# A change to a kernel

A Trainium2 kernel in raw Bass. Each change is traced through the code before it is run; then its result is given, and at the end why.

## The inputs

From the reference program:

~~~python
kernel_name = 'mk_gnn_preln_d1_gnn_r8_f757e2'
_drawn_inputs = setup_inputs
def setup_inputs(seed: int=0):
    np.random.seed(seed)
    _w = jnp.asarray
    def _rec_inputs():
        import jax
        import jax.numpy as jnp
        _gk = jax.random.key(seed)
        x = -0.0005121 + 1.001 * jax.random.normal(jax.random.fold_in(_gk, 1), (6250, 64), jnp.float32)
        src = jax.random.randint(jax.random.fold_in(_gk, 2), (200000,), 0, 6250, jnp.int32)
        dst = jax.random.randint(jax.random.fold_in(_gk, 3), (200000,), 0, 6250, jnp.int32)
        _o = jnp.argsort(dst, stable=True)
        src = src[_o]
        dst = dst[_o]
        node_vec = jax.random.uniform(jax.random.fold_in(_gk, 12), (6250,), jnp.float32, 0.0, 0.999957)
        return (x, src, dst, node_vec)
    x, src, dst, node_vec = _rec_inputs()
    def _L0_gnn_setup():
        import jax, jax.numpy as jnp
        import numpy as np
        N_NODES = 6250
        N_EDGES = 50000
        D_IN = 64
        D_OUT = 64
        G_HID = 128
        F_HID = 64
        HEADS = 4
        NEG_SLOPE = 0.2
        def _lrelu(v):
            return jnp.where(v >= 0, v, NEG_SLOPE * v)
        key = jax.random.key(seed)
        ks = jax.random.split(key, 8)
        x = jax.random.normal(ks[0], (N_NODES, D_IN), dtype=jnp.float32)
        edge_index = jax.random.randint(ks[1], (2, N_EDGES), 0, N_NODES, dtype=jnp.int64)
        pos = jax.random.uniform(ks[2], (N_NODES,), dtype=jnp.float32)
        s = 0.05
        gate_w1 = jax.random.normal(ks[3], (HEADS, F_HID, 2 * D_IN), dtype=jnp.float32) * s
        gate_w2 = jax.random.normal(ks[4], (HEADS, 1, F_HID), dtype=jnp.float32) * s
        msg_w1 = jax.random.normal(ks[5], (HEADS, G_HID, 2 * D_IN), dtype=jnp.float32) * s
        msg_w2 = jax.random.normal(ks[6], (HEADS, D_OUT, G_HID), dtype=jnp.float32) * s
        return {'x': x, 'edge_index': edge_index, 'pos': pos, 'gate_w1': gate_w1, 'gate_w2': gate_w2, 'msg_w1': msg_w1, 'msg_w2': msg_w2}
    _L0_gnn_all = _L0_gnn_setup()
    _L0_gnn_in = {k: v for k, v in _L0_gnn_all.items() if k in ('gate_w1', 'gate_w2', 'msg_w1', 'msg_w2')}
    del _L0_gnn_all
    return {'x': x, 'src': src, 'dst': dst, 'node_vec': node_vec, 'L0_gnn_gate_w1': _L0_gnn_in['gate_w1'], 'L0_gnn_gate_w2': _L0_gnn_in['gate_w2'], 'L0_gnn_msg_w1': _L0_gnn_in['msg_w1'], 'L0_gnn_msg_w2': _L0_gnn_in['msg_w2']}
def setup_inputs(seed=0):
    import zlib
    import numpy as np
    out = dict(_drawn_inputs(seed))
    spreads = {}
    factors = {}
    for name, (base, spread) in spreads.items():
        noise = np.random.default_rng([zlib.crc32(name.encode()), seed]).standard_normal(out[name].shape)
        drawn = base * np.exp(spread * noise) if base else spread * noise
        out[name] = jnp.asarray(drawn.astype(out[name].dtype))
    for name, factor in factors.items():
        out[name] = (out[name] * factor).astype(out[name].dtype)
    return out
~~~

## The kernel

This version passes the check below. Parts that the changes do not touch are left out, as marked.

~~~python
from contextlib import ExitStack
import concourse.bass as bass
from concourse import mybir
F32 = mybir.dt.float32
F16 = mybir.dt.float16
F32R = mybir.dt.float32r
BF16 = mybir.dt.bfloat16
I32 = mybir.dt.int32
ALU = mybir.AluOpType
ACT = mybir.ActivationFunctionType
AX = mybir.AxisListType
RMAX = bass.bass_isa.ReduceOp.max
P = 128
NEG_SLOPE = 0.2
EPS = 1e-5
GROUP = 256
TILES = GROUP // P
# ... lines 18 to 24 stand in the diff
    E = src.shape[0]
    HEADS, G_HID, _ = msg_w1.shape
    F_HID = gate_w1.shape[1]
    assert D == 64 and G_HID == P and F_HID == 64 and HEADS == 4
    BLOCKS = -(-N // P)
    LAST = N - (BLOCKS - 1) * P
# ... lines 31 to 39 stand in the diff
    GROUPS += -GROUPS % SLOTS
# ... lines 41 to 49 stand in the diff
    VALS = HEADS * D
# ... lines 51 to 59 stand in the diff
    place_d = nc.dram_tensor("place_d", [TC * P, P], BF16).ap()
    place_flat = place_d.rearrange("t p -> (t p)")
    node_d = nc.dram_tensor("node_d", [BUCKETS * P, HROW], F32).ap()
    with ExitStack() as ctx:
        def sb(name, shape, dt):
            return ctx.enter_context(nc.sbuf_tensor(name, shape, dt))
        def ps(name, shape, dt=F32):
            return ctx.enter_context(nc.psum_tensor(name, shape, dt))
        def sem(name):
            return ctx.enter_context(nc.semaphore(name))
        ident = sb("ident", [P, P], F32)
        ident_h = sb("ident_h", [P, P], F16)
# ... lines 72 to 77 stand in the diff
        iota_group = sb("iota_group", [P, GROUPS], F32)
        xs = sb("xs", [P, BLOCKS, D], F32)
# ... lines 80 to 84 left out
        w1 = sb("w1", [P, HID_CHUNKS, P], F32)
# ... lines 86 to 102 left out
        work = acc[:, :, :].rearrange("p b r -> p (b r)")[:, 0:8 * NJ].rearrange("p (k j) -> p k j", j=NJ)
        h32 = work[:, 6:8, :].rearrange("p k j -> p (k j)")[:, 0:BLOCKS * D].rearrange("p (b d) -> p b d", d=D)
        mask = sb("mask", [P, NJ], BF16)
        src_i, blk_i, rank_p, rank_t = (work[:, k, :].bitcast(I32) for k in range(4))
        cum, rank, picked = work[:, 4, :], work[:, 5, :], work[:, 6:8, :]
# ... lines 108 to 137 stand in the diff
        stage_addr = sb("stage_addr", [P, 2, BATCH], I32)
        skey = sb("skey", [P, T], I32)
        sdst = sb("sdst", [P, T], I32)
        splace = sb("splace", [P, T], F32)
        splace_b = sb("splace_b", [P, TC * P], BF16)
        place_t = sb("place_t", [P, TC, P], BF16)
# ... lines 144 to 160 left out
        empty = skey[:, 3 * BLOCKS * HEADS:(3 * HEADS + 1) * BLOCKS].bitcast(F32)
# ... lines 162 to 168 stand in the diff
        ps_w = [ps_a[c][:, 0, :].rearrange("p (a e) -> p a e", a=2) for c in range(PAIRS)]
        s_const = sem("s_const")
# ... lines 171 to 187 left out
        s_sign = sem("s_sign")
# ... lines 189 to 199 left out
        s_staged = sem("s_staged")
        s_seen = sem("s_seen")
        s_scat = [sem(f"s_scat{u}") for u in range(2)]
        s_latep = sem("s_latep")
        s_lstaged = sem("s_lstaged")
        s_late = [sem(f"s_late{u}") for u in range(2)]
        s_moved = sem("s_moved")
        s_summed = sem("s_summed")
        s_tally = sem("s_tally")
        s_skey = sem("s_skey")
        s_place = sem("s_place")
        s_pt = sem("s_pt")
        s_ptc = sem("s_ptc")
        s_pout = sem("s_pout")
# ... lines 214 to 234 left out
        s_clear = sem("s_clear")
# ... lines 236 to 242 stand in the diff
        def _(sp):
            sp.wait_ge(s_pre, 2)
            sp.dma_start(src_i[0:FULL, :], src[0:FULL * NJ].rearrange("(p j) -> p j", j=NJ)).then_inc(s_ein, 16)
            sp.dma_start(src_i[FULL:FULL + 1, 0:REST], src[FULL * NJ:E].rearrange("(p j) -> p j", p=1)).then_inc(s_ein, 16)
            sp.dma_start(dst_i[0:FULL, :], dst[0:FULL * NJ].rearrange("(p j) -> p j", j=NJ)).then_inc(s_ein, 16)
# ... lines 248 to 257 left out
            sp.dma_start(w1[:, 2:2 + HEADS, :], msg_w1.rearrange("h f e -> f h e")).then_inc(s_win, 16)
            for h in range(HEADS):
                sp.dma_start(w2[(h % 2) * D:(h % 2 + 1) * D, h // 2, :], msg_w2[h, :, :]).then_inc(s_win, 16)
            sp.dma_start(key_d, skey[:, :]).then_inc(s_pad, 16)
            sp.wait_ge(s_node, 1)
# ... lines 263 to 273 stand in the diff
                blk = sp.value_load(blk_row[0:1, bass.ds(g, 1)], min_val=0, max_val=BLOCKS)
                if not (isinstance(g, int) and g < SLOTS):
                    sp.wait_ge(s_x, g - SLOTS + 1)
                    sp.wait_ge(s_pick, g - SLOTS + 1)
                sp.dma_start(hblk[:, u, :], node_d[bass.ds(blk * P, P), 0:D]).then_inc(s_in[u], 16)
                sp.dma_start(place_bc[:, u, :],
                             place_flat[bass.ds(g * GROUP, GROUP)].rearrange("(o n) -> o n", o=1)
# ... lines 281 to 302 stand in the diff
            sp.dma_start(out[(BLOCKS - 1) * P:N, :], xc[0:LAST, BLOCKS - 1, :]).then_inc(s_out, 16)
            sp.wait_ge(s_out, 32)
        @block.gpsimd
        def _(pool):
            pool.memset(ident[:, :], 0.0).then_inc(s_const, 1)
# ... lines 308 to 312 left out
            pool.iota(iota_group[:, :], pattern=[[1, GROUPS]], base=0, channel_multiplier=0,
                      allow_small_or_imprecise_dtypes=True).then_inc(s_const, 1)
            pool.wait_ge(s_const, 5)
            pool.affine_select(out=ident[:, :], in_=ident[:, :], compare_op=ALU.not_equal, fill=1.0,
                               base=0, pattern=[[-1, P]], channel_multiplier=1).then_inc(s_const, 1)
# ... lines 318 to 335 stand in the diff
            def add_picked(b, u):
# ... lines 337 to 354 left out
            with pool.Fori(0, NJ_EARLY // (2 * BATCH)) as j:
                for u in range(2):
# ... lines 357 to 365 stand in the diff
            pool.wait_ge(s_place, 1)
            pool.wait_ge(s_nout, 16)
            def gather(g, i, u):
# ... lines 369 to 376 left out
                for t in range(TILES):
                    pool.indirect_dma_start(
                        out=rows[:, u, t, :], out_offset=None, in_=node_d,
                        in_offset=bass.IndirectOffsetOnAxis(ap=idx[:, u, t:t + 1], axis=0)).then_inc(s_rows[u], 16)
            def weigh(g, s):
                pool.wait_ge(s_wgt, g + 1)
                pool.tensor_tensor(vals[:, s, :, 0:VALS].rearrange("p t (h d) -> p t h d", d=D),
# ... lines 384 to 390 stand in the diff
                        if not first:
# ... lines 392 to 412 stand in the diff
            for h in range(HEADS):
# ... lines 414 to 428 stand in the diff
            signs(0, True)
# ... lines 430 to 460 left out
            def step(g, u, late, left=3, done=2):
                s = u % 2
                if done > 1:
                    high(g - 2, s)
                if left > 2:
                    copy_feat(g + 2, (u + 2) % 3)
                if left > 1:
                    relu(g + 1, 1 - s, 0)
                if done > 0:
                    exponentials(g - 1, 1 - s)
                if left > 1:
                    relu(g + 1, 1 - s, 1)
                    relu(g + 1, 1 - s, 2)
                if late and done > 0:
                    leaving(g - 1, 1 - s)
                act.wait_ge(s_l2, g + 1)
                if not (isinstance(g, int) and g < 1):
                    act.wait_ge(s_beta, g)
                act.activation(scaled[:, :, :], ps_b[:, :, 0:VALS + HEADS], ACT.Copy,
                               scale=NEG_SLOPE).then_inc(s_scaled, 1)
            def run(begin, end, late):
                g = begin * SLOTS
                copy_feat(g, 0)
                copy_feat(g + 1, 1)
                for c in range(PAIRS):
                    relu(g, 0, c)
                for u in range(SLOTS):
                    step(g + u, u, late, done=u)
                with act.Fori(begin + 1, end - 1) as i:
                    for u in range(SLOTS):
                        step(i * SLOTS + u, u, late)
                for u in range(SLOTS):
                    step((end - 1) * SLOTS + u, u, late, left=SLOTS - u)
                if late:
                    leaving(end * SLOTS - 1, 1)
                high(end * SLOTS - 2, 0)
# ... lines 497 to 504 stand in the diff
            def link(ins):
                chain[0] += 1
                ins.then_inc(s_v, 1)
                dve.wait_ge(s_v, chain[0])
# ... lines 509 to 579 left out
            dve.tensor_tensor(w2_lo[:, :], w2t[:, :], w2_hi[:, :], ALU.subtract).then_inc(s_wcopy, 1)
# ... lines 581 to 625 stand in the diff
            dve.tensor_copy(blk_row[:, GROUPS // 2:GROUPS], ps_a_flat[1][:, 0:GROUPS // 2]).then_inc(s_blkrow, 1)
# ... lines 627 to 631 left out
            def early_places(b, u):
# ... lines 633 to 640 left out
                dve.tensor_tensor_scan(cums[u], ones_b[:, 0:NJ_EARLY], masks[u], cur[:, 0:1],
                                       ALU.mult, ALU.add).then_inc(s_cum, 1)
                dve.tensor_scalar(bucket[:, :], bucket[:, :], 1.0, None, ALU.add).then_inc(s_first, 1)
# ... lines 644 to 652 stand in the diff
            with dve.Fori(2, BUCKETS // 2) as b2:
                for u in range(2):
# ... lines 655 to 672 stand in the diff
                link(dve.tensor_scalar(rank_t[:, a:b], rank_i[:, a:b], 7, None, ALU.logical_shift_right))
                link(dve.scalar_tensor_tensor(rank_i[:, a:b], rank_p[:, a:b], float(T), rank_t[:, a:b],
                                              ALU.mult, ALU.add))
# ... lines 676 to 705 stand in the diff
                    dve.wait_ge(s_x, g - 1)
# ... lines 707 to 734 left out
            def low(g, s):
# ... lines 736 to 738 left out
                dve.tensor_tensor(vals_lo[:, s, :, :], vals[:, s, :, :], vals_hi[:, s, :, :].bitcast(F32),
                                  ALU.subtract).then_inc(s_vals, 1)
            def leaving(g, s):
                if not (isinstance(g, int) and g < 2):
                    dve.wait_ge(s_seg, g - 1)
# ... lines 744 to 753 stand in the diff
                    dve.wait_ge(s_weighed, g - 1)
# ... lines 755 to 767 stand in the diff
                    compare(g + 3, i + (u + 3) // SLOTS, (u + 3) % SLOTS)
                if done > 2:
                    add_up(g - 3, blk)
                if done > 1:
                    low(g - 2, s)
                if done > 0 and not late:
                    leaving(g - 1, 1 - s)
                if left > 1:
                    relu_low(g + 1, 1 - s, 0)
                if done > 0:
                    weights(g - 1, 1 - s, (u - 1) % SLOTS)
                    if late:
                        weigh(g - 1, 1 - s)
# ... lines 781 to 802 stand in the diff
                add_up(g - 2, blks[0])
                low(g - 1, 0)
                if not late:
                    leaving(g, 1)
                weights(g, 1, SLOTS - 1)
                if late:
                    weigh(g, 1)
# ... lines 810 to 819 stand in the diff
            sums = acc[:, 0:BLOCKS, VALS:VALS + HEADS]
# ... lines 821 to 837 left out
        def _(pe):
# ... lines 839 to 846 left out
            for k in range(2):
                last = pe.transpose(ps_x[:, 0, k * P:(k + 1) * P], w2[:, k, :], ident[:, :])
# ... lines 849 to 853 left out
            for k in range(2):
                last = pe.matmul(ps_b[:, 0, VALS:VALS + HEADS], w1[:, k, :],
# ... lines 856 to 875 stand in the diff
                pe.wait_ge(s_rows[u], (i + 1) * 32)
                if not (isinstance(g, int) and g < 1):
                    pe.wait_ge(s_feat, g)
                for part in range(2):
                    cols = slice(part * D, (part + 1) * D)
                    pe.matmul(ps_x[0:D, part, :], hblk[:, u, :].bitcast(F16)[:, cols], pick[:, u % 2, :], start=True, stop=True)
                    for t in range(TILES):
                        last = pe.matmul(ps_x[D:P, part, t * P:(t + 1) * P], rows[:, u, t, 0:D].bitcast(F16)[:, cols], ident_h[:, :],
# ... lines 884 to 935 left out
            def step(i, u, left=3, done=2):
                g = i * SLOTS + u
                if left > 2:
                    features(g + 2, i + (u + 2) // SLOTS, (u + 2) % SLOTS)
                if left > 1:
                    layer1(g + 1, (u + 1) % 3)
# ... lines 942 to 948 stand in the diff
                layer1(g, 0)
                for u in range(SLOTS):
                    step(begin, u, done=u)
# ... lines 952 to 969 stand in the diff
# ... lines 970 to 986 left out
~~~

## The check

Each version is built for the chip and then run in the instruction-level simulator with its race detector on. The run must end, and the outputs must be finite and agree with the reference within bounds. A version can fail by a data race, a semaphore race, a deadlock, NaN or inf, wrong values, a read of memory that it has not written, or a refusal by the build. The simulator fills memory that was never written with NaN and refuses most reads of bytes that still belong to an earlier tile.

## Change 1, to the kernel above

~~~diff
--- before.py
+++ after.py
@@ -18,7 +18,7 @@
 SLOTS = 6
 BATCH = 8
 LATE_BATCH = SLOTS
-LATE = 720
+NJ_EARLY = 608
 PAD_KEY = 255
 def gnn_preln_kernel(nc, x, src, dst, node_vec, gate_w1, gate_w2, msg_w1, msg_w2, out):
     N, D = x.shape
@@ -31,9 +31,7 @@
     BUCKETS = BLOCKS + 1
     NJ = -(-E // P)
     NJ += -NJ % (2 * BATCH)
-    LATE_BODIES = LATE // (2 * LATE_BATCH)
-    NJ_LATE = LATE_BODIES * 2 * LATE_BATCH
-    NJ_EARLY = NJ - NJ_LATE
+    NJ_LATE = NJ - NJ_EARLY
     FULL = E // NJ
     REST = E - FULL * NJ
     GROUPS = (P * NJ + BUCKETS * (GROUP - 1)) // GROUP
@@ -41,9 +39,12 @@
     BODIES = GROUPS // SLOTS
     T = GROUPS * TILES
     TC = -(-T // P)
-    EARLY_BODIES = LATE_BODIES + 1
-    T_EARLY = EARLY_BODIES * SLOTS * TILES
-    TC_EARLY = -(-T_EARLY // P)
+    RUN_1 = (P * NJ_EARLY - BUCKETS * (GROUP - 1)) // GROUP // SLOTS
+    COLS_1 = NJ_EARLY + (RUN_1 - 1) * 2 * LATE_BATCH
+    RUN_2 = RUN_1 + (NJ - COLS_1) // (2 * LATE_BATCH) + 1
+    COLS = (0, NJ_EARLY, COLS_1, NJ)
+    RUNS = (0, RUN_1, RUN_2, BODIES)
+    TILE = tuple(r * SLOTS * TILES for r in RUNS)
     SHARED = BUCKETS // 2
     HID_CHUNKS = (HEADS * F_HID + HEADS * G_HID) // P
     PAIRS = HID_CHUNKS // 2
@@ -51,9 +52,10 @@
     VROW = VALS + HEADS + 1
     VCOLS = VROW + VROW % 2
     HROW = D + 1
-    assert EARLY_BODIES * SLOTS <= (P * NJ_EARLY - BUCKETS * (GROUP - 1)) // GROUP
-    assert NJ_EARLY % (2 * BATCH) == 0 and NJ_EARLY // (2 * BATCH) > BUCKETS + 1
-    assert TC_EARLY <= 8 and TC - TC_EARLY + 1 <= 16 and 2 * BUCKETS <= P
+    assert (NJ - COLS_1) % (2 * LATE_BATCH) == 0
+    assert RUN_2 * SLOTS <= (P * COLS_1 - BUCKETS * (GROUP - 1)) // GROUP
+    assert NJ_EARLY % (2 * BATCH) == 0 and NJ_EARLY // (2 * BATCH) > BUCKETS // 2 + 1
+    assert 2 * BUCKETS <= P and all(-(-TILE[r + 1] // P) - TILE[r] // P <= 8 for r in range(3))
     assert FULL == P - 1 and BUCKETS <= F_HID and D * 2 == P
     key_d = nc.dram_tensor("key_d", [P, T], I32).ap()
     key_flat = key_d.rearrange("p (t o) -> (p t) o", o=1)
@@ -72,6 +74,7 @@
         ident_b = sb("ident_b", [P, P], BF16)
         before = sb("before", [P, P], F32)
         steps = sb("steps", [P, P], F32)
+        steps_3 = sb("steps_3", [P, P], F32)
         ones = sb("ones", [P, P], F32)
         iota_row = sb("iota_row", [P, P], F32)
         iota_col = sb("iota_col", [P, 1], F32)
@@ -108,30 +111,35 @@
         masks = [mask[:, 0:NJ_EARLY], work[:, 0, :].bitcast(BF16)[:, 0:NJ_EARLY]]
         cums = [work[:, k, 0:NJ_EARLY] for k in (4, 2)]
         moves = [work[:, k, 0:NJ_EARLY] for k in (1, 3)]
+        moves_2 = [work[:, k, NJ_EARLY:2 * NJ_EARLY] for k in (1, 3)]
+        moved_late = work[:, 1, 0:COLS_1 - NJ_EARLY]
         count_mask = work[:, 3, :].bitcast(BF16)[:, 0:NJ_LATE]
+        past_3 = work[:, 0, 0:GROUPS]
         dst_i = sb("dst_i", [P, NJ], I32)
         blk_b = sb("blk_b", [P, NJ], BF16)
         ones_b = sb("ones_b", [P, NJ], BF16)
         bias = sb("bias", [P, 1], F32)
-        sign_sum = sb("sign_sum", [P, 2, BUCKETS + 1], F32)
-        count = sb("count", [P, 2, BUCKETS], F32)
-        totals = sb("totals", [P, 4, BUCKETS], F32)
+        sign_sum = sb("sign_sum", [P, 3, BUCKETS + 1], F32)
+        count = sb("count", [P, 3, BUCKETS], F32)
         grp_i = sb("grp_i", [P, BUCKETS], I32)
-        full = sb("full", [P, BUCKETS], F32)
-        left = sb("left", [P, BUCKETS], F32)
-        left_at = sb("left_at", [P, BUCKETS], F32)
+        full = sb("full", [P, 2, BUCKETS], F32)
+        groups = sb("groups", [P, BUCKETS], F32)
+        at = sb("at", [P, 3, BUCKETS], F32)
         ends = sb("ends", [P, P], F32)
-        end_full, end_left = ends[:, 0:BUCKETS], ends[:, BUCKETS:2 * BUCKETS]
-        early_tab = sb("early_tab", [P, BUCKETS, 3], F32)
-        late_tab = sb("late_tab", [P, BUCKETS], F32)
+        ends_3 = sb("ends_3", [P, BUCKETS], F32)
+        w1_flat = w1[:, :, :].rearrange("p c e -> p (c e)")
+        totals = w1_flat[:, 0:6 * BUCKETS].rearrange("p (k b) -> p k b", b=BUCKETS)
+        early_tab = w1_flat[:, 6 * BUCKETS:11 * BUCKETS].rearrange("p (b k) -> p b k", k=5)
+        late_tab = w1_flat[:, 11 * BUCKETS:15 * BUCKETS].rearrange("p (b k) -> p b k", k=4)
         end_col = sb("end_col", [P, 1], F32)
+        end_col_3 = sb("end_col_3", [P, 1], F32)
         tmp_b = sb("tmp_b", [P, BUCKETS], F32)
         blk_row = sb("blk_row", [P, GROUPS], I32)
         bucket = sb("bucket", [P, 1], F32)
         bucket_l = sb("bucket_l", [P, 1], F32)
         bucket_c = sb("bucket_c", [P, 1], F32)
-        cur = sb("cur", [P, 3], F32)
-        cur_l = sb("cur_l", [P, 1], F32)
+        cur = sb("cur", [P, 5], F32)
+        cur_l = sb("cur_l", [P, 4], F32)
         sign_out = mask[:, :]
         rank_i = sb("rank_i", [P, NJ], I32)
         stage_key = sb("stage_key", [P, 2, BATCH], I32)
@@ -162,7 +170,8 @@
         ps_a = [ps(f"ps_a{c}", [P, 2, GROUP]) for c in range(PAIRS)]
         ps_x = ps("ps_x", [P, 2, GROUP])
         ps_b = ps("ps_b", [P, TILES, 512])
-        ps_s = ps("ps_s", [P, 512])[:, 0:VCOLS]
+        ps_s_bank = ps("ps_s", [P, 512])
+        ps_s = ps_s_bank[:, 0:VCOLS]
         ps_t = ps("ps_t", [P, 8, P], BF16)
         ps_pos = ps_b[:, 0, 0:64]
         ps_a_flat = [ps_a[c][:, :, :].rearrange("p a g -> p (a g)") for c in range(PAIRS)]
@@ -236,7 +245,7 @@
         s_final = sem("s_final")
         s_out = sem("s_out")
         block = ctx.enter_context(nc.Block())
-        N_CONST = 12
+        N_CONST = 13
         N_XIN = 4
         N_WIN = 6
         @block.sync
@@ -263,11 +272,13 @@
             sp.dma_start(node_d.rearrange("(b p) r -> p b r", p=P), node[:, :, :]).then_inc(s_nout, 16)
             for u in range(2):
                 sp.wait_ge(s_scat[u], 16 * NJ_EARLY // 2)
-            sp.dma_start(skey[:, 0:T_EARLY], key_d[:, 0:T_EARLY]).then_inc(s_skey, 16)
+            sp.dma_start(skey[:, 0:TILE[1]], key_d[:, 0:TILE[1]]).then_inc(s_skey, 16)
             sp.wait_ge(s_ptc, 1)
-            sp.dma_start(place_d[0:TC_EARLY * P, :].rearrange("(a t) p -> t a p", t=P),
-                         place_t[:, 0:TC_EARLY, :]).then_inc(s_pout, 16)
-            sp.wait_ge(s_pout, 16)
+            blocks = -(-TILE[1] // P)
+            sp.dma_start(place_d[0:blocks * P, :].rearrange("(a t) p -> t a p", t=P),
+                         place_t[:, 0:blocks, :]).then_inc(s_pout, 16)
+            places_out = 16
+            sp.wait_ge(s_pout, places_out)
             sp.wait_ge(s_nout, 16)
             sp.wait_ge(s_blkrow, 1)
             def load(g, i, u):
@@ -281,22 +292,24 @@
                              .to_broadcast([P, GROUP])).then_inc(s_in[u], 16)
             for u in range(SLOTS):
                 load(u, 0, u)
-            with sp.Fori(1, EARLY_BODIES) as i:
-                for u in range(SLOTS):
-                    load(i * SLOTS + u, i, u)
-            for u in range(2):
-                sp.wait_ge(s_late[u], 16 * NJ_LATE // 2)
-            sp.dma_start(skey[:, T_EARLY:T], key_d[:, T_EARLY:T]).then_inc(s_skey, 16)
-            sp.wait_ge(s_ptc, 3)
-            if T_EARLY % P:
-                sp.dma_start(place_d[T_EARLY:TC_EARLY * P, :],
-                             place_t[T_EARLY % P:P, TC_EARLY - 1, :]).then_inc(s_pout, 16)
-            sp.dma_start(place_d[TC_EARLY * P:TC * P, :].rearrange("(a t) p -> t a p", t=P),
-                         place_t[:, TC_EARLY:TC, :]).then_inc(s_pout, 16)
-            sp.wait_ge(s_pout, 48 if T_EARLY % P else 32)
-            with sp.Fori(EARLY_BODIES, BODIES) as i:
-                for u in range(SLOTS):
-                    load(i * SLOTS + u, i, u)
+            for r in range(3):
+                with sp.Fori(max(RUNS[r], 1), RUNS[r + 1]) as i:
+                    for u in range(SLOTS):
+                        load(i * SLOTS + u, i, u)
+                if r < 2:
+                    for u in range(2):
+                        sp.wait_ge(s_late[u], (RUNS[r + 1] - 1 - r) * 16 * LATE_BATCH)
+                    a, z = TILE[r + 1:r + 3]
+                    sp.dma_start(skey[:, a:z], key_d[:, a:z]).then_inc(s_skey, 16)
+                    sp.wait_ge(s_ptc, r + 2)
+                    if a % P:
+                        sp.dma_start(place_d[a:a + P - a % P, :], place_t[a % P:P, a // P, :]).then_inc(s_pout, 16)
+                        places_out += 16
+                    k, end = -(-a // P), -(-z // P)
+                    sp.dma_start(place_d[k * P:end * P, :].rearrange("(a t) p -> t a p", t=P),
+                                 place_t[:, k:end, :]).then_inc(s_pout, 16)
+                    places_out += 16
+                    sp.wait_ge(s_pout, places_out)
             sp.wait_ge(s_final, 1)
             sp.dma_start(out[0:(BLOCKS - 1) * P, :].rearrange("(b p) d -> p b d", p=P),
                          xc[:, 0:BLOCKS - 1, :]).then_inc(s_out, 16)
@@ -318,18 +331,23 @@
             pool.affine_select(out=before[:, :], in_=ones[:, :], compare_op=ALU.is_gt, fill=0.0,
                                base=0, pattern=[[1, P]], channel_multiplier=-1).then_inc(s_const, 1)
             pool.affine_select(out=steps[:, :], in_=ones[:, :], compare_op=ALU.is_gt, fill=0.0,
-                               base=2 * BUCKETS - 1, pattern=[[0, P]], channel_multiplier=-1).then_inc(s_const, 1)
-            pool.wait_ge(s_const, 8)
+                               base=2 * BUCKETS, pattern=[[0, P]], channel_multiplier=-1).then_inc(s_const, 1)
+            pool.affine_select(out=steps_3[:, :], in_=ones[:, :], compare_op=ALU.is_gt, fill=0.0,
+                               base=BLOCKS, pattern=[[0, P]], channel_multiplier=-1).then_inc(s_const, 1)
+            pool.wait_ge(s_const, 9)
             pool.tensor_copy(ident_h[:, :], ident[:, :]).then_inc(s_const, 1)
             pool.tensor_copy(ident_b[:, :], ident[:, :]).then_inc(s_const, 1)
             pool.memset(rank[:, :], 0.0).then_inc(s_const, 1)
             pool.affine_select(out=steps[:, :], in_=steps[:, :], compare_op=ALU.not_equal, fill=-float(BLOCKS),
                                base=-BLOCKS, pattern=[[0, P]], channel_multiplier=1).then_inc(s_const, 1)
+            pool.wait_ge(s_const, N_CONST - 1)
+            pool.affine_select(out=steps[:, :], in_=steps[:, :], compare_op=ALU.not_equal, fill=-float(BLOCKS),
+                               base=-(BUCKETS + BLOCKS), pattern=[[0, P]], channel_multiplier=1).then_inc(s_const, 1)
             pool.wait_ge(s_wmax, 1)
             pool.partition_all_reduce(w_all[:, :], w_abs[:, :], P, RMAX).then_inc(s_wmaxa, 1)
             pool.wait_ge(s_const, N_CONST)
             def add_places(b, u):
-                pool.wait_ge(s_moved, b + 1)
+                pool.wait_ge(s_moved, 3 * b + 3)
                 pool.tensor_tensor(moves[u], moves[u], cums[u], ALU.add).then_inc(s_summed, 1)
                 if not (isinstance(b, int) and b < 2):
                     add_picked(b - 2, u)
@@ -357,9 +375,9 @@
                     pool.wait_ge(s_staged, j * 4 + (2 * u + 2))
                     pool.sem_inc(s_seen, 1)
                     scatter(u, 0, BATCH, s_scat)
-            def late_scatter(i, u):
+            def late_scatter(n, u):
                 if u % (SLOTS // 2) == 0:
-                    pool.wait_ge(s_lstaged, i * 4 + (2 if u == 0 else 4))
+                    pool.wait_ge(s_lstaged, n * 4 + (2 if u == 0 else 4))
                     pool.sem_inc(s_seen, 1)
                 k = 2 * (u % (SLOTS // 2))
                 scatter(u // (SLOTS // 2), k, k + 2, s_late)
@@ -384,7 +402,7 @@
                                    beta[:, s, :, 0:VALS].rearrange("p t (h d) -> p t h d", d=D),
                                    vals[:, s, :, VALS:VALS + HEADS].unsqueeze(3).to_broadcast([P, TILES, HEADS, D]),
                                    ALU.mult).then_inc(s_weighed, 1)
-            def body(i, late, first=False, last=False):
+            def body(r, i, first=False, last=False):
                 for u in range(SLOTS):
                     g = i * SLOTS + u
                     if u == 0:
@@ -392,21 +410,20 @@
                             gather(g + SLOTS - 1, i, SLOTS - 1)
                     elif not last:
                         gather(g + SLOTS - 1, i + 1, u - 1)
-                    if late:
+                    if r < 2:
                         if not last:
-                            late_scatter(i, u)
+                            late_scatter(i - r, u)
                     else:
                         weigh(g, u % 2)
-            def run(begin, end, late):
+            for r in range(3):
+                begin, end = RUNS[r:r + 2]
+                pool.wait_ge(s_place, 2 * r + 1)
                 for u in range(SLOTS):
                     gather(begin * SLOTS + u, begin, u)
-                body(begin, late, first=True)
+                body(r, begin, first=True)
                 with pool.Fori(begin + 1, end - 1) as i:
-                    body(i, late)
-                body(end - 1, late, last=True)
-            run(0, EARLY_BODIES, True)
-            pool.wait_ge(s_place, 3)
-            run(EARLY_BODIES, BODIES, False)
+                    body(r, i)
+                body(r, end - 1, last=True)
         @block.scalar
         def _(act):
             act.wait_ge(s_pre, 5)
@@ -414,15 +431,15 @@
                 act.dma_start(w2t[(h % 2) * F_HID:(h % 2 + 1) * F_HID,
                                   VALS + h // 2 * HEADS + h:VALS + h // 2 * HEADS + h + 1],
                               gate_w2[h, :, :].rearrange("o f -> f o")).then_inc(s_win, 16)
-            parts = ((0, NJ_EARLY), (NJ_EARLY, NJ))
+            parts = tuple(zip(COLS[:-1], COLS[1:]))
             act.wait_ge(s_blk, 1)
             def signs(b, both):
-                for k, (a, z) in enumerate(parts[0:1 + both]):
+                for k, (a, z) in enumerate(parts if both else parts[0:1]):
                     act.activation(sign_out[:, a:z], blk_b[:, a:z], ACT.Sign, bias=bias[:, 0:1],
                                    accum_out=sign_sum[:, k, bass.ds(b, 1)]).then_inc(s_sign, 1)
             def count_buckets(begin, end, both):
                 with act.Fori(begin, end) as b:
-                    act.wait_ge(s_sign, b * 2 if both else b + (SHARED + 1))
+                    act.wait_ge(s_sign, b * 3 if both else b + 2 * (SHARED + 1))
                     act.activation(bias[:, :], bias[:, :], ACT.Copy, bias=-1.0).then_inc(s_bias, 1)
                     act.wait_ge(s_bias, b)
                     signs(b, both)
@@ -497,8 +514,8 @@
                 exponentials(end * SLOTS - 1, 1)
                 high(end * SLOTS - 1, 1)
             act.wait_ge(s_place, 2)
-            run(0, EARLY_BODIES, True)
-            run(EARLY_BODIES, BODIES, False)
+            for r in range(3):
+                run(RUNS[r], RUNS[r + 1], late=(r < 2))
         @block.vector
         def _(dve):
             chain = [0]
@@ -581,45 +598,60 @@
             with dve.Fori(0, BUCKETS - SHARED) as b:
                 dve.tensor_scalar(count_mask, blk_b[:, NJ_EARLY:NJ], bucket_c[:, 0:1], None,
                                   ALU.is_equal).then_inc(s_tally, 1)
-                dve.wait_ge(s_tally, b * 3 + 1)
-                dve.tensor_reduce(count[:, 1, bass.ds(b + SHARED, 1)], count_mask, AX.X, ALU.add).then_inc(s_tally, 1)
+                dve.wait_ge(s_tally, b * 4 + 1)
+                for k in (1, 2):
+                    dve.tensor_reduce(count[:, k, bass.ds(b + SHARED, 1)],
+                                      count_mask[:, COLS[k] - NJ_EARLY:COLS[k + 1] - NJ_EARLY],
+                                      AX.X, ALU.add).then_inc(s_tally, 1)
                 dve.tensor_scalar(bucket_c[:, :], bucket_c[:, :], 1.0, None, ALU.add).then_inc(s_tally, 1)
-                dve.wait_ge(s_tally, b * 3 + 3)
-            dve.wait_ge(s_sign, BUCKETS + SHARED + 1)
+                dve.wait_ge(s_tally, b * 4 + 4)
+            dve.wait_ge(s_sign, BUCKETS + 2 * (SHARED + 1))
             link(dve.memset(sign_sum[:, 0, BUCKETS:BUCKETS + 1], -float(NJ_EARLY)))
-            for k, end in enumerate((BUCKETS, SHARED)):
+            for k, end in enumerate((BUCKETS, SHARED, SHARED)):
                 link(dve.tensor_tensor(count[:, k, 0:end], sign_sum[:, k, 0:end], sign_sum[:, k, 1:end + 1],
                                        ALU.subtract))
                 last = dve.tensor_scalar(count[:, k, 0:end], count[:, k, 0:end], 0.5, None, ALU.mult)
             last.then_inc(s_count, 1)
             dve.wait_ge(s_pref, 1)
-            link(dve.tensor_copy(totals[:, :, :].rearrange("p k b -> p (k b)"), ps_s[:, 0:4 * BUCKETS]))
-            pre_early, pre_late, all_early, all_late = (totals[:, k, :] for k in range(4))
-            link(dve.tensor_copy(grp_i[:, :], all_early))
-            link(dve.tensor_scalar(grp_i[:, :], grp_i[:, :], GROUP.bit_length() - 1, None, ALU.logical_shift_right))
-            link(dve.tensor_copy(full[:, :], grp_i[:, :]))
-            link(dve.tensor_tensor_scan(end_full, ones[:, 0:BUCKETS], full[:, :], 0.0, ALU.mult, ALU.add))
-            link(dve.scalar_tensor_tensor(tmp_b[:, :], full[:, :], -float(GROUP), all_early, ALU.mult, ALU.add))
-            link(dve.tensor_tensor(tmp_b[:, :], tmp_b[:, :], all_late, ALU.add))
-            link(dve.tensor_scalar(grp_i[:, :], tmp_b[:, :], float(GROUP - 1), None, ALU.add))
-            link(dve.tensor_scalar(grp_i[:, :], grp_i[:, :], GROUP.bit_length() - 1, None, ALU.logical_shift_right))
-            link(dve.tensor_copy(left[:, :], grp_i[:, :]))
-            link(dve.tensor_tensor_scan(end_left, ones[:, 0:BUCKETS], left[:, :], ends[:, BUCKETS - 1:BUCKETS],
-                                        ALU.mult, ALU.add))
-            link(dve.tensor_tensor(left_at[:, :], end_left, left[:, :], ALU.subtract))
-            link(dve.tensor_tensor(tmp_b[:, :], end_full, full[:, :], ALU.subtract))
-            link(dve.scalar_tensor_tensor(tmp_b[:, :], tmp_b[:, :], float(GROUP), pre_early, ALU.mult, ALU.add))
-            dve.tensor_scalar(early_tab[:, :, 0:1].rearrange("p b o -> p (b o)"), tmp_b[:, :], -1.0, None, ALU.add)
-            dve.tensor_scalar(early_tab[:, :, 1:2].rearrange("p b o -> p (b o)"), end_full, float(GROUP), None, ALU.mult)
-            link(dve.tensor_tensor(late_tab[:, :], left_at[:, :], end_full, ALU.subtract))
-            link(dve.tensor_scalar(early_tab[:, :, 2:3].rearrange("p b o -> p (b o)"), late_tab[:, :], float(GROUP), None,
-                                   ALU.mult))
-            link(dve.tensor_tensor(late_tab[:, :], left_at[:, :], full[:, :], ALU.subtract))
-            link(dve.scalar_tensor_tensor(late_tab[:, :], late_tab[:, :], float(GROUP), all_early, ALU.mult, ALU.add))
-            link(dve.tensor_tensor(late_tab[:, :], late_tab[:, :], pre_late, ALU.add))
-            link(dve.tensor_scalar(late_tab[:, :], late_tab[:, :], -1.0, None, ALU.add))
+            link(dve.tensor_copy(w1_flat[:, 0:6 * BUCKETS], ps_s_bank[:, 0:6 * BUCKETS]))
+            before_0, before_1, before_2, all_0, all_1, all_2 = (totals[:, k, :] for k in range(6))
+            link(dve.tensor_tensor(all_1, all_1, all_0, ALU.add))
+            link(dve.tensor_tensor(all_2, all_2, all_1, ALU.add))
+            first_group = 0.0
+            for k, (edges, scan) in enumerate(((all_0, ends[:, 0:BUCKETS]), (all_1, ends[:, BUCKETS:2 * BUCKETS]),
+                                               (all_2, ends_3[:, :]))):
+                link(dve.tensor_scalar(grp_i[:, :], edges, float(GROUP - 1 if k == 2 else 0), None, ALU.add))
+                link(dve.tensor_scalar(grp_i[:, :], grp_i[:, :], GROUP.bit_length() - 1, None, ALU.logical_shift_right))
+                link(dve.tensor_copy(groups[:, :], grp_i[:, :]))
+                if k < 2:
+                    link(dve.tensor_copy(full[:, k, :], groups[:, :]))
+                if k > 0:
+                    link(dve.tensor_tensor(groups[:, :], groups[:, :], full[:, k - 1, :], ALU.subtract))
+                link(dve.tensor_tensor_scan(scan, ones[:, 0:BUCKETS], groups[:, :], first_group, ALU.mult, ALU.add))
+                first_group = scan[:, BUCKETS - 1:BUCKETS]
+                link(dve.tensor_tensor(at[:, k, :], scan, groups[:, :], ALU.subtract))
+                if k > 0:
+                    link(dve.tensor_tensor(at[:, k, :], at[:, k, :], full[:, k - 1, :], ALU.subtract))
+                link(dve.tensor_scalar(at[:, k, :], at[:, k, :], float(GROUP), None, ALU.mult))
+            for k in range(2):
+                link(dve.tensor_scalar(full[:, k, :], full[:, k, :], float(GROUP), None, ALU.mult))
+            def column(tab, k):
+                return tab[:, :, k:k + 1].rearrange("p b o -> p (b o)")
+            link(dve.scalar_tensor_tensor(column(early_tab, 0), at[:, 0, :], -1.0, before_0, ALU.add, ALU.add))
+            for k in range(2):
+                link(dve.tensor_tensor(column(early_tab, 1 + 2 * k), at[:, 0, :], full[:, k, :], ALU.add))
+                link(dve.tensor_tensor(column(early_tab, 2 + 2 * k), at[:, k + 1, :], at[:, k, :], ALU.subtract))
+            link(dve.scalar_tensor_tensor(column(late_tab, 0), at[:, 1, :], -1.0, before_1, ALU.add, ALU.add))
+            link(dve.tensor_tensor(column(late_tab, 0), column(late_tab, 0), all_0, ALU.add))
+            link(dve.tensor_tensor(column(late_tab, 1), at[:, 1, :], full[:, 1, :], ALU.add))
+            link(dve.tensor_tensor(column(late_tab, 2), at[:, 2, :], at[:, 1, :], ALU.subtract))
+            link(dve.scalar_tensor_tensor(column(late_tab, 3), at[:, 2, :], -1.0, before_2, ALU.add, ALU.add))
+            link(dve.tensor_tensor(column(late_tab, 3), column(late_tab, 3), all_1, ALU.add))
             link(dve.tensor_tensor(ends[:, :], ends[:, :], ident[:, :], ALU.mult))
-            link(dve.tensor_reduce(end_col[:, :], ends[:, :], AX.X, ALU.add))
+            dve.tensor_reduce(end_col[:, :], ends[:, :], AX.X, ALU.add)
+            link(dve.tensor_tensor(ends_3[:, :], ends_3[:, :], ident[:, 0:BUCKETS], ALU.mult))
+            link(dve.tensor_reduce(end_col_3[:, :], ends_3[:, :], AX.X, ALU.add))
+            link(dve.tensor_scalar(past_3, iota_group[:, :], end_col_3[:, 0:1], None, ALU.is_ge))
             dve.tensor_scalar(iota_group[:, :], iota_group[:, :], end_col[:, 0:1], None, ALU.is_ge).then_inc(s_past, 1)
             dve.wait_ge(s_blkp, 1)
             dve.tensor_copy(blk_row[:, 0:GROUPS // 2], ps_a_flat[0][:, 0:GROUPS // 2])
@@ -644,9 +676,13 @@
                 dve.wait_ge(s_cum, b + 1)
                 dve.tensor_scalar(moves[u], cums[u], cur[:, 1:2], cur[:, 2:3],
                                   ALU.is_ge, ALU.mult).then_inc(s_moved, 1)
+                dve.tensor_scalar(moves_2[u], cums[u], cur[:, 3:4], cur[:, 4:5],
+                                  ALU.is_ge, ALU.mult).then_inc(s_moved, 1)
                 if not (isinstance(b, int) and b < 1):
                     pick_places(b - 1, 1 - u)
-                dve.wait_ge(s_moved, b + 1)
+                dve.wait_ge(s_moved, 3 * b + 2)
+                dve.tensor_tensor(moves[u], moves[u], moves_2[u], ALU.add).then_inc(s_moved, 1)
+                dve.wait_ge(s_moved, 3 * b + 3)
                 dve.wait_ge(s_first, 2 * b + 2)
             for b in range(4):
                 early_places(b, b % 2)
@@ -655,18 +691,25 @@
                     early_places(b2 * 2 + u, u)
             pick_places(BUCKETS - 1, 1)
             def late_places(b):
-                cols = slice(NJ_EARLY, NJ)
-                dve.tensor_copy(cur_l[:, :], late_tab[:, bass.ds(b, 1)]).then_inc(s_latep, 1)
+                cols, part_1, part_2 = (slice(*COLS[1::2]), slice(*COLS[1:3]), slice(*COLS[2:4]))
+                dve.tensor_copy(cur_l[:, :], late_tab[:, bass.ds(b, 1), :].rearrange("p b k -> p (b k)")).then_inc(s_latep, 1)
                 dve.tensor_scalar(mask[:, cols], blk_b[:, cols], bucket_l[:, 0:1], None, ALU.is_equal).then_inc(s_latep, 1)
-                dve.wait_ge(s_latep, b * 6 + 2)
-                dve.tensor_tensor_scan(cum[:, cols], ones_b[:, cols], mask[:, cols], cur_l[:, 0:1],
+                dve.wait_ge(s_latep, b * 9 + 2)
+                dve.tensor_tensor_scan(cum[:, part_1], ones_b[:, part_1], mask[:, part_1], cur_l[:, 0:1],
                                        ALU.mult, ALU.add).then_inc(s_latep, 1)
-                dve.wait_ge(s_latep, b * 6 + 3)
+                dve.tensor_tensor_scan(cum[:, part_2], ones_b[:, part_2], mask[:, part_2], cur_l[:, 3:4],
+                                       ALU.mult, ALU.add).then_inc(s_latep, 1)
+                dve.wait_ge(s_latep, b * 9 + 4)
+                dve.tensor_scalar(moved_late, cum[:, part_1], cur_l[:, 1:2], cur_l[:, 2:3],
+                                  ALU.is_ge, ALU.mult).then_inc(s_latep, 1)
+                dve.wait_ge(s_latep, b * 9 + 5)
+                dve.tensor_tensor(cum[:, part_1], cum[:, part_1], moved_late, ALU.add).then_inc(s_latep, 1)
+                dve.wait_ge(s_latep, b * 9 + 6)
                 dve.tensor_tensor(picked[:, 0, cols], cum[:, cols], mask[:, cols], ALU.mult).then_inc(s_latep, 1)
-                dve.wait_ge(s_latep, b * 6 + 4)
+                dve.wait_ge(s_latep, b * 9 + 7)
                 dve.tensor_tensor(rank[:, cols], rank[:, cols], picked[:, 0, cols], ALU.add).then_inc(s_latep, 1)
                 dve.tensor_scalar(bucket_l[:, :], bucket_l[:, :], 1.0, None, ALU.add).then_inc(s_latep, 1)
-                dve.wait_ge(s_latep, b * 6 + 6)
+                dve.wait_ge(s_latep, b * 9 + 9)
             def addresses(a, b):
                 link(dve.tensor_copy(rank_i[:, a:b], rank[:, a:b]))
                 dve.tensor_scalar(rank_p[:, a:b], rank_i[:, a:b], P - 1, None, ALU.bitwise_and)
@@ -676,30 +719,32 @@
             def stage(j, u, batch, staged):
                 dve.tensor_copy(stage_addr[:, u, 0:batch], rank_i[:, bass.ds(j, batch)]).then_inc(staged, 1)
                 dve.tensor_copy(stage_key[:, u, 0:batch], dst_i[:, bass.ds(j, batch)]).then_inc(staged, 1)
-            def stage_early(j):
-                for u in range(2):
-                    dve.wait_ge(s_scat[u], j * (16 * BATCH))
-                    stage(j * (2 * BATCH) + u * BATCH, u, BATCH, s_staged)
+            def stage_early(j, u):
+                dve.wait_ge(s_scat[u], j * (16 * BATCH))
+                stage(j * (2 * BATCH) + u * BATCH, u, BATCH, s_staged)
             dve.wait_ge(s_rank, BUCKETS)
             addresses(0, NJ_EARLY)
             for u in range(2):
                 stage(u * BATCH, u, BATCH, s_staged)
-            with dve.Fori(1, BUCKETS + 1) as j:
-                stage_early(j)
-                late_places(j - 1)
-            with dve.Fori(BUCKETS + 1, NJ_EARLY // (2 * BATCH)) as j:
-                stage_early(j)
+            with dve.Fori(1, BUCKETS // 2 + 1) as j:
+                for u in range(2):
+                    stage_early(j, u)
+                    late_places(j * 2 + (u - 2))
+            with dve.Fori(BUCKETS // 2 + 1, NJ_EARLY // (2 * BATCH)) as j:
+                for u in range(2):
+                    stage_early(j, u)
             addresses(NJ_EARLY, NJ)
             dve.memset(acc[:, :, :], 0.0).then_inc(s_clear, 1)
-            def decode(a, b, loads):
-                dve.wait_ge(s_skey, 16 * loads)
+            def decode(r):
+                a, b = TILE[r:r + 2]
+                dve.wait_ge(s_skey, 16 * (r + 1))
                 dve.tensor_scalar(sdst[:, a:b], skey[:, a:b], 8, None, ALU.logical_shift_right).then_inc(s_place, 1)
                 link(dve.tensor_scalar(skey[:, a:b], skey[:, a:b], 255, None, ALU.bitwise_and))
                 dve.tensor_copy(splace[:, a:b], skey[:, a:b])
                 dve.tensor_copy(splace_b[:, a:b], skey[:, a:b]).then_inc(s_place, 1)
-            def turned(k, a, b):
-                dve.wait_ge(s_pt, k)
-                dve.tensor_copy(place_t[:, a:b, :], ps_t[:, 0:b - a, :]).then_inc(s_ptc, 1)
+                dve.wait_ge(s_pt, r + 1)
+                k, end = a // P, -(-b // P)
+                dve.tensor_copy(place_t[:, k:end, :], ps_t[:, 0:end - k, :]).then_inc(s_ptc, 1)
             def compare(g, i, u):
                 dve.wait_ge(s_in[u], (i + 1) * 32)
                 if not (isinstance(g, int) and g < 2):
@@ -744,10 +789,10 @@
                 dve.tensor_tensor(leave[:, s, :, :], iota_row[:, :].unsqueeze(1).to_broadcast([P, TILES, P]),
                                   splace[:, bass.ds(g * TILES, TILES)].unsqueeze(2).to_broadcast([P, TILES, P]),
                                   ALU.is_equal).then_inc(s_leave, 1)
-            def stage_late(i, slot):
-                if not isinstance(i, int):
-                    dve.wait_ge(s_late[slot], i * (16 * LATE_BATCH))
-                stage(i * (2 * LATE_BATCH) + (NJ_EARLY + slot * LATE_BATCH), slot, LATE_BATCH, s_lstaged)
+            def stage_late(n, slot):
+                if not (isinstance(n, int) and n < 1):
+                    dve.wait_ge(s_late[slot], n * (16 * LATE_BATCH))
+                stage(n * (2 * LATE_BATCH) + (NJ_EARLY + slot * LATE_BATCH), slot, LATE_BATCH, s_lstaged)
             def leaky(g, s):
                 dve.wait_ge(s_scaled, g + 1)
                 if not (isinstance(g, int) and g < 2):
@@ -755,13 +800,14 @@
                     dve.wait_ge(s_expa, g - 1)
                 dve.tensor_tensor(beta[:, s, :, :], ps_b[:, :, 0:VALS + HEADS], scaled[:, :, :],
                                   ALU.max).then_inc(s_beta, 1)
-            def step(i, u, late, done=3, left=4):
+            def step(r, i, u, done=3, left=4):
                 g = i * SLOTS + u
                 s = u % 2
                 if done > 0:
                     leaky(g - 1, 1 - s)
+                late = r < 2
                 if late and left > SLOTS and u in (0, 2):
-                    stage_late(i, u // 2)
+                    stage_late(i - r, u // 2)
                 if done > 2:
                     blk = dve.value_load(blk_row[0:1, bass.ds(g - 3, 1)], min_val=0, max_val=BLOCKS)
                 if left > 3:
@@ -781,22 +827,22 @@
                 if left > 1:
                     relu_low(g + 1, 1 - s, 1)
                     relu_low(g + 1, 1 - s, 2)
-            def run(begin, end, late):
+            def run(r):
+                begin, end = RUNS[r:r + 2]
+                late = r < 2
                 for u in range(3):
                     compare(begin * SLOTS + u, begin, u)
                 for c in range(PAIRS):
                     relu_low(begin * SLOTS, 0, c)
                 for u in range(SLOTS):
-                    step(begin, u, late, done=u, left=SLOTS + 1)
+                    step(r, begin, u, done=u, left=SLOTS + 1)
                 with dve.Fori(begin + 1, end - 1) as i:
                     for u in range(SLOTS):
-                        step(i, u, late, left=SLOTS + 1)
+                        step(r, i, u, left=SLOTS + 1)
                 if late:
-                    decode(T_EARLY, T, 2)
-                    turned(2, TC_EARLY - 1, TC_EARLY + 7)
-                    turned(3, TC_EARLY + 7, TC)
+                    decode(r + 1)
                 for u in range(SLOTS):
-                    step(end - 1, u, late, left=SLOTS - u)
+                    step(r, end - 1, u, left=SLOTS - u)
                 g = end * SLOTS - 1
                 blks = [dve.value_load(blk_row[0:1, k:k + 1], min_val=0, max_val=BLOCKS) for k in (g - 2, g - 1, g)]
                 leaky(g, 1)
@@ -810,10 +856,9 @@
                 low(g, 1)
                 add_up(g - 1, blks[1])
                 add_up(g, blks[2])
-            decode(0, T_EARLY, 1)
-            turned(1, 0, TC_EARLY)
-            run(0, EARLY_BODIES, True)
-            run(EARLY_BODIES, BODIES, False)
+            decode(0)
+            for r in range(3):
+                run(r)
             mean = stat[:, 0, 0:1]
             dve.tensor_scalar(mean, power[:, 5:6].bitcast(F32), 1.0 / HEADS, None, ALU.mult)
             dve.wait_ge(s_acc, GROUPS)
@@ -856,20 +901,22 @@
                                  w2t[:, VALS + k * HEADS:VALS + (k + 1) * HEADS], start=(k == 0), stop=(k == 1))
             last.then_inc(s_lin, 1)
             pe.wait_ge(s_count, 1)
-            pe.matmul(ps_s[:, 0:2 * BUCKETS], before[:, :], count[:, :, :].rearrange("p k b -> p (k b)"), start=True, stop=True)
-            pe.matmul(ps_s[:, 2 * BUCKETS:4 * BUCKETS], ones[:, :], count[:, :, :].rearrange("p k b -> p (k b)"),
+            pe.matmul(ps_s_bank[:, 0:3 * BUCKETS], before[:, :], count[:, :, :].rearrange("p k b -> p (k b)"), start=True, stop=True)
+            pe.matmul(ps_s_bank[:, 3 * BUCKETS:6 * BUCKETS], ones[:, :], count[:, :, :].rearrange("p k b -> p (k b)"),
                       start=True, stop=True).then_inc(s_pref, 1)
             pe.wait_ge(s_past, 1)
             pe.wait_ge(s_wcopy, 1)
             for k in range(2):
-                last = pe.matmul(ps_a_flat[k][:, 0:GROUPS // 2], steps[:, :],
-                                 iota_group[:, k * (GROUPS // 2):(k + 1) * (GROUPS // 2)], start=True, stop=True)
+                half = slice(k * (GROUPS // 2), (k + 1) * (GROUPS // 2))
+                pe.matmul(ps_a_flat[k][:, 0:GROUPS // 2], steps[:, :], iota_group[:, half], start=True, stop=False)
+                last = pe.matmul(ps_a_flat[k][:, 0:GROUPS // 2], steps_3[:, :], past_3[:, half],
+                                 start=False, stop=True)
             last.then_inc(s_blkp, 1)
-            def turn(k, a, b):
-                if k > 1:
-                    pe.wait_ge(s_ptc, k - 1)
-                for c in range(a, b):
-                    last = pe.transpose(ps_t[:, c - a, :], splace_b[:, c * P:(c + 1) * P], ident_b[:, :])
+            def turn(r):
+                pe.wait_ge(s_place, 2 * r + 2)
+                k, end = TILE[r] // P, -(-TILE[r + 1] // P)
+                for c in range(k, end):
+                    last = pe.transpose(ps_t[:, c - k, :], splace_b[:, c * P:(c + 1) * P], ident_b[:, :])
                 last.then_inc(s_pt, 1)
             def features(g, i, u):
                 pe.wait_ge(s_pick, g + 1)
@@ -942,7 +989,8 @@
                 layer2(g, u % 2, u % 3)
                 if done > 1:
                     segment(g - 2, u % 2)
-            def run(begin, end):
+            def run(r):
+                begin, end = RUNS[r:r + 2]
                 g = begin * SLOTS
                 features(g, begin, 0)
                 features(g + 1, begin, 1)
@@ -952,18 +1000,15 @@
                 with pe.Fori(begin + 1, end - 1) as i:
                     for u in range(SLOTS):
                         step(i, u)
-                if begin == 0:
-                    pe.wait_ge(s_place, 4)
-                    turn(2, TC_EARLY - 1, TC_EARLY + 7)
-                    turn(3, TC_EARLY + 7, TC)
+                if r < 2:
+                    turn(r + 1)
                 for u in range(SLOTS):
                     step(end - 1, u, left=SLOTS - u)
                 segment(end * SLOTS - 2, 0)
                 segment(end * SLOTS - 1, 1)
-            pe.wait_ge(s_place, 2)
-            turn(1, 0, TC_EARLY)
-            run(0, EARLY_BODIES)
-            run(EARLY_BODIES, BODIES)
+            turn(0)
+            for r in range(3):
+                run(r)
 _INS = ['x', 'src', 'dst', 'node_vec', 'L0_gnn_gate_w1', 'L0_gnn_gate_w2', 'L0_gnn_msg_w1', 'L0_gnn_msg_w2']
 _OUTS = [((6250, 64), 'float32')]
 def kernel(**inputs):
~~~

### Trace

1. Hunks, in order.
- Constants: `NJ_EARLY = 608`; `RUN_1`, `COLS_1`, `RUN_2`, `COLS`, `RUNS`, `TILE` replace the two-run sizes.
- Buffers: `steps_3`, `moves_2`, `moved_late`, `past_3`, `ends_3`, `end_col_3`; `totals`, `early_tab`, `late_tab` become views of `w1`; `cur` and `cur_l` widen; `ps_s_bank` exposes a whole bank.
- `N_CONST` goes from 12 to 13.
- SP: three load loops; two mid-kernel `skey`/`place_d` transfers.
- Pool: `steps` base 100, a new `steps_3` select, a second in-place select on `steps`; `s_moved` waits of `3 * b + 3`; three runs.
- ACT: three sign parts, new `s_sign` thresholds, three runs.
- DVE: `s_tally` by 4, new tables, `s_latep` by 9, `decode(r)` with the `ps_t` copy folded in, three runs.
- PE: 150-column count matmuls, a two-term `steps` matmul, `turn(r)`.

2. Sizes. E=200000 gives NJ=1568, BUCKETS=50, GROUPS=834, BODIES=139, T=1668, TC=14. RUN_1 = 65074//256//6 = 42. COLS_1 = 608+41*12 = 1100. RUN_2 = 42+39+1 = 82. TILE = (0, 504, 984, 1668). The asserts hold: 468 % 12 = 0, 492 <= 500, 38 > 26, and the place blocks number 4, 5 and 7. SBUF growth is small, since the tables moved into `w1`.

3. Late staging. Run 0 scatters in bodies 0..40 with n=0..40; run 1 scatters in 42..80 with n=41..79. That is 80*12 = 960 columns, exactly NJ_LATE. SP waits `(RUNS[r + 1] - 1 - r) * 16 * LATE_BATCH`, so 41*96 and 80*96, which match. At n=41 `stage_late` sees an int but not n<1, so its wait stays.

4. Could the decode in mid-run deadlock? SP's last run-0 load, g=251, needs `s_x` and `s_pick` at 246. DVE pauses after step 245, having compared up to 248, and PE pauses after features(247). Both counts are reached, so SP reaches its `skey` DMA.

5. `turn` lost its `s_ptc` wait. Can turn(1) overwrite `ps_t` while DVE still copies it? turn(1) waits `s_place` 4, which DVE increments after decode(0)'s copy in its own FIFO. The order is kept by `pe.wait_ge(s_place, 2 * r + 2)`.

6. ACT now runs `leaving` in run 1 but waits only for `s_place` 2. leaving(252) lies in step 253, after step 252's `act.wait_ge(s_l2, g + 1)`. layer2(252) follows turn(1) on PE, hence `s_place` 4, hence the new `splace` columns. Ordered.

7. `place_d`. Rows 504:512 are rewritten from `place_t[120:128, 3]`, then 512:1024; later 984:1024, then 1024:1792. `s_pout` totals 16, 48 and 80 agree with `places_out`. The initial contents of the `splace_b` tail are set in left-out lines.

8. Counts. `s_sign`: three increments for b=0..25 and one for b=26..49, total 50+52 = 102, equal to `BUCKETS + 2 * (SHARED + 1)`. `s_tally` has four increments per trip and waits at 1 and 4. `s_latep` has nine, and the waits 2, 4, 5, 6, 7, 9 follow each producer. `s_moved` has three per bucket, and Pool waits 3b+3.

9. Tables. `at[k]` is (start group minus earlier full groups) times 256. Early ranks shift by at1-at0, then by at2-at1. Part 2 starts at at2-1+before_2+all_1. The arithmetic is consistent. `w1_flat` has 768 columns and 750 are used; PE's printed reads of `w1` precede its `s_pref`. Other readers of `w1` are left out. The 300 PSUM columns fit one 512-column bank.

10. `steps`. Entries 0..99 are 1, with -49 at 49 and at 99; `steps_3` covers p<49. Block numbers come out right if both selects land in sequence.

11. Does `s_const` order them? Old Pool count: `wait_ge(s_const, 5)`, then `ident` 6, `before` 7, `steps` 8, and `wait_ge(s_const, 8)`; then `ident_h` 9, `ident_b` 10, `rank` memset 11, in-place `steps` select 12. That equals the old `N_CONST`, so five increments precede `ident`. The hidden lines fit this.

12. New count: `ident` 6, `before` 7, `steps` 8, `steps_3` 9, and `wait_ge(s_const, 9)` is right. Then `ident_h` 10, `ident_b` 11, `rank` memset 12, first in-place `steps` select 13, second select 14. Two increments were added, but `N_CONST` rose by only one.

13. `pool.wait_ge(s_const, N_CONST - 1)` therefore waits for 12, which the `rank` memset provides. The first select on `steps`, the 13th, may still be in flight when the second reads and rewrites the same `steps[:, :]`. Does another line order the pair? Between them stands only that wait.

14. Does Pool's own queue order them? The Trainium skill's GPSIMD page says completion gates only what waits on the semaphore and does not hold back the next Pool instruction. Each core keeps its own 16 partitions here, so silicon may give the right bytes. Nothing on the page orders the read after the write through a semaphore, though, and the kernel waits before each comparable in-place Pool select (5, 8 formerly, 9 now).

15. Consumers of `N_CONST` = 13 can also pass before the 14th increment. PE reads `steps` only after `s_past`, late in a DVE chain; whether that chain passes `s_wmaxa`, which Pool signals after the second select, is left out. This is weaker than step 13.

16. Weighing. Runs, staging, tables and transfers balance. The unmatched count is at `steps`: a read-modify-write of a buffer whose previous Pool write no wait covers. It comes in the constant setup, before any main loop, and does not depend on data. It cannot hang for want of increments, because all thresholds are below the totals. The forecast is a data race on `steps`; a pass remains possible only if the detector takes same-queue Pool order as enough.

Verdict before the run: it fails with a data race (chance of passing: 10 in 100).

### Result

The version failed with a data race.

~~~text
RaceCondition: Single-core race (core 0)
READ(steps) without proper synchronization with prior op WRITE(steps) which is Pool instruction #18, but this READ is only synchronized with Pool instructions through #17.
Prior Instruction I-790 :  PL TensorScalarAffineSelect out=[dt.float32@steps_set:[[128, 128], [1, 128]]] in=[R[Pool_val_-1035730944_791], dt.float32@steps_set:[[128, 128], [1, 128]]] base=-49 pattern=[[0, 128]] channel_multiplier=1 compare_op=AluOpType.not_equal fill_value=nan  update:S[s_const]++1
Current Instruction I-794 :  PL TensorScalarAffineSelect out=[dt.float32@steps_set:[[128, 128], [1, 128]]] in=[R[Pool_val_-1035730944_795], dt.float32@steps_set:[[128, 128], [1, 128]]] base=-99 pattern=[[0, 128]] channel_multiplier=1 compare_op=AluOpType.not_equal fill_value=nan  update:S[s_const]++1
~~~

## Trying a fix

Step 13 found it. Instruction #18 is the first in-place `steps` select (base=-49), whose increment is the 13th; the base=-99 select reads `steps` after waiting for only 12, hence "through #17". `N_CONST` must be 14, mending this wait and step 15's consumers too.

~~~diff
--- before.py
+++ after.py
@@ -246,5 +246,5 @@
         s_out = sem("s_out")
         block = ctx.enter_context(nc.Block())
-        N_CONST = 13
+        N_CONST = 14
         N_XIN = 4
         N_WIN = 6
~~~

`N_CONST - 1` becomes 13, so the second select waits for the first, and waits for `N_CONST` cover the second as the 14th increment. A hang would need fewer than five increments before `ident`, which the message's order makes unlikely. The main risk is a fault hidden so far, such as a left-out reader of `w1` after the tables are written there, or a race in the three runs. The printed counts balance, which favours a pass. Chance of passing: 73 in 100.

The patched version passed the check.

The run confirms that with `N_CONST = 14` the check passes, and no second fault showed; the patched version was not run on a chip. The patch cures the fault: the wait of 13 includes the first in-place select's increment. It keeps all of change 1, and the waits for `N_CONST` now also cover the second select. The first increments stand partly in left-out lines, but the message fixes their number: the wait for 12 covers Pool instructions through #17, the one before the first in-place select, and the printed lines from the `ident` select on bring seven of those 12, so five precede it. The printed code shows no other place to mend.

## Why change 1 failed

The deciding rule comes from the message: a Pool read must be synchronized with the earlier Pool write, and queue order does not count for the check. Before the change, `pool.wait_ge(s_const, 8)` stood between the first select on `steps` and the single in-place one, and waits on the old total covered that last select.

Harm on a chip is unclear. Both selects use the same partitions, so each core rereads its own bytes, while the Trainium skill's GPSIMD page reports stale reads where a different core wrote the partitions.

The trace in hindsight. The forecast was right. Steps 12 and 13 decided it.

One reason in step 16 is false: "all thresholds are below the totals". Step 8's own `s_sign` wait is 102 against a total of 102, so some thresholds equal their totals; equality does not hang for want of increments either.

Step 11's "five increments precede `ident`" rested on left-out lines and was inferred from the old total of 12; the message bears it out.

Step 15's second weakness, `N_CONST` waits passing before the 14th increment, is absent from the patched version, where they wait for 14. Whether it could be reached in the failing version was not tested. The pass also supports the conclusions of steps 3 to 10 in the simulator.

To carry over. When a change adds semaphore increments and a wait is written relative to a total such as `N_CONST - 1`, recount every increment in issue order and check that the wait's value is at least the count that the needed producer's increment brings, even between two instructions on the Pool queue.
